# DLRM tower: ninth table on the one-hot path, written-out stage plan, final product moved to another PSUM bank, layer 2 split by halves, PE warm-up

A Trainium2 kernel in raw Bass, reviewed for correctness before it was run.

## The reference

~~~python
import numpy as np
import jax
import jax.numpy as jnp
def _softmax(x, axis=-1):
    return jax.nn.softmax(x, axis=axis)
def _gelu(x):
    return jax.nn.gelu(x, approximate=True)
def _silu(x):
    return jax.nn.silu(x)
def _sigmoid(x):
    return jax.nn.sigmoid(x)
def _layernorm(x, axis=-1, eps=1e-05):
    m = jnp.mean(x, axis=axis, keepdims=True)
    v = jnp.var(x, axis=axis, keepdims=True)
    return (x - m) / jnp.sqrt(v + eps)
def _scatter_add(tgt, idx, src, axis=0):
    return tgt.at[idx].add(src)
def _segment_sum(src, seg, n):
    return jax.ops.segment_sum(src, seg, n)
kernel_name = 'mk_dlrm_tower_d1_rec_r8_a82f13'
def setup_inputs(seed: int=0):
    np.random.seed(seed)
    _w = jnp.asarray
    def _rec_inputs():
        import jax
        import jax.numpy as jnp
        _tk = jax.random.key(seed)
        ids = jnp.stack([jax.random.randint(jax.random.fold_in(_tk, 200 + f), (512,), 0, v, jnp.int32) for f, v in enumerate([1250, 12500, 125000, 1000, 12500, 1000, 1000, 1250, 12500, 1250, 1000, 1000, 1000, 1000, 12500, 1250, 1000, 12500, 12500, 12500, 1000, 1000, 1000, 12500, 1250, 1000])], axis=1)
        tbl_0 = 0.05 * jax.random.normal(jax.random.fold_in(_tk, 500 + 0), (1250, 128), jnp.float32)
        tbl_1 = 0.05 * jax.random.normal(jax.random.fold_in(_tk, 500 + 1), (12500, 128), jnp.float32)
        tbl_2 = 0.05 * jax.random.normal(jax.random.fold_in(_tk, 500 + 2), (125000, 128), jnp.float32)
        tbl_3 = 0.05 * jax.random.normal(jax.random.fold_in(_tk, 500 + 3), (1000, 128), jnp.float32)
        tbl_4 = 0.05 * jax.random.normal(jax.random.fold_in(_tk, 500 + 4), (12500, 128), jnp.float32)
        tbl_5 = 0.05 * jax.random.normal(jax.random.fold_in(_tk, 500 + 5), (1000, 128), jnp.float32)
        tbl_6 = 0.05 * jax.random.normal(jax.random.fold_in(_tk, 500 + 6), (1000, 128), jnp.float32)
        tbl_7 = 0.05 * jax.random.normal(jax.random.fold_in(_tk, 500 + 7), (1250, 128), jnp.float32)
        tbl_8 = 0.05 * jax.random.normal(jax.random.fold_in(_tk, 500 + 8), (12500, 128), jnp.float32)
        tbl_9 = 0.05 * jax.random.normal(jax.random.fold_in(_tk, 500 + 9), (1250, 128), jnp.float32)
        tbl_10 = 0.05 * jax.random.normal(jax.random.fold_in(_tk, 500 + 10), (1000, 128), jnp.float32)
        tbl_11 = 0.05 * jax.random.normal(jax.random.fold_in(_tk, 500 + 11), (1000, 128), jnp.float32)
        tbl_12 = 0.05 * jax.random.normal(jax.random.fold_in(_tk, 500 + 12), (1000, 128), jnp.float32)
        tbl_13 = 0.05 * jax.random.normal(jax.random.fold_in(_tk, 500 + 13), (1000, 128), jnp.float32)
        tbl_14 = 0.05 * jax.random.normal(jax.random.fold_in(_tk, 500 + 14), (12500, 128), jnp.float32)
        tbl_15 = 0.05 * jax.random.normal(jax.random.fold_in(_tk, 500 + 15), (1250, 128), jnp.float32)
        tbl_16 = 0.05 * jax.random.normal(jax.random.fold_in(_tk, 500 + 16), (1000, 128), jnp.float32)
        tbl_17 = 0.05 * jax.random.normal(jax.random.fold_in(_tk, 500 + 17), (12500, 128), jnp.float32)
        tbl_18 = 0.05 * jax.random.normal(jax.random.fold_in(_tk, 500 + 18), (12500, 128), jnp.float32)
        tbl_19 = 0.05 * jax.random.normal(jax.random.fold_in(_tk, 500 + 19), (12500, 128), jnp.float32)
        tbl_20 = 0.05 * jax.random.normal(jax.random.fold_in(_tk, 500 + 20), (1000, 128), jnp.float32)
        tbl_21 = 0.05 * jax.random.normal(jax.random.fold_in(_tk, 500 + 21), (1000, 128), jnp.float32)
        tbl_22 = 0.05 * jax.random.normal(jax.random.fold_in(_tk, 500 + 22), (1000, 128), jnp.float32)
        tbl_23 = 0.05 * jax.random.normal(jax.random.fold_in(_tk, 500 + 23), (12500, 128), jnp.float32)
        tbl_24 = 0.05 * jax.random.normal(jax.random.fold_in(_tk, 500 + 24), (1250, 128), jnp.float32)
        tbl_25 = 0.05 * jax.random.normal(jax.random.fold_in(_tk, 500 + 25), (1000, 128), jnp.float32)
        _rk = jax.random.fold_in(_tk, 7)
        r_dense_features = -0.000520686 + 1.00062 * jax.random.normal(jax.random.fold_in(_rk, 101), (512, 128), jnp.float32)
        W_top1 = 0.0405887 * jax.random.normal(jax.random.fold_in(_tk, 801), (607, 512), jnp.float32)
        W_top2 = 0.0441942 * jax.random.normal(jax.random.fold_in(_tk, 802), (512, 256), jnp.float32)
        W_top3 = 0.0625 * jax.random.normal(jax.random.fold_in(_tk, 803), (256, 1), jnp.float32)
        b_top1 = jnp.zeros((512,), jnp.float32)
        b_top2 = jnp.zeros((256,), jnp.float32)
        return (r_dense_features, ids, tbl_0, tbl_1, tbl_2, tbl_3, tbl_4, tbl_5, tbl_6, tbl_7, tbl_8, tbl_9, tbl_10, tbl_11, tbl_12, tbl_13, tbl_14, tbl_15, tbl_16, tbl_17, tbl_18, tbl_19, tbl_20, tbl_21, tbl_22, tbl_23, tbl_24, tbl_25, W_top1, b_top1, W_top2, b_top2, W_top3)
    r_dense_features, ids, tbl_0, tbl_1, tbl_2, tbl_3, tbl_4, tbl_5, tbl_6, tbl_7, tbl_8, tbl_9, tbl_10, tbl_11, tbl_12, tbl_13, tbl_14, tbl_15, tbl_16, tbl_17, tbl_18, tbl_19, tbl_20, tbl_21, tbl_22, tbl_23, tbl_24, tbl_25, W_top1, b_top1, W_top2, b_top2, W_top3 = _rec_inputs()
    def _L0_rec_setup():
        import jax, jax.numpy as jnp
        import numpy as np
        NUM_SPARSE = 26
        EMBED_DIM = 128
        BATCH = 2048
        key = jax.random.key(seed)
        k1, k2 = jax.random.split(key)
        dense_features = jax.random.normal(k1, (BATCH, EMBED_DIM), dtype=jnp.float32)
        sparse_features = jax.random.normal(k2, (BATCH, NUM_SPARSE, EMBED_DIM), dtype=jnp.float32)
        return {'dense_features': dense_features, 'sparse_features': sparse_features}
    _L0_rec_all = _L0_rec_setup()
    _L0_rec_in = {k: v for k, v in _L0_rec_all.items() if k in ()}
    del _L0_rec_all
    return {'r_dense_features': r_dense_features, 'ids': ids, 'tbl_0': tbl_0, 'tbl_1': tbl_1, 'tbl_2': tbl_2, 'tbl_3': tbl_3, 'tbl_4': tbl_4, 'tbl_5': tbl_5, 'tbl_6': tbl_6, 'tbl_7': tbl_7, 'tbl_8': tbl_8, 'tbl_9': tbl_9, 'tbl_10': tbl_10, 'tbl_11': tbl_11, 'tbl_12': tbl_12, 'tbl_13': tbl_13, 'tbl_14': tbl_14, 'tbl_15': tbl_15, 'tbl_16': tbl_16, 'tbl_17': tbl_17, 'tbl_18': tbl_18, 'tbl_19': tbl_19, 'tbl_20': tbl_20, 'tbl_21': tbl_21, 'tbl_22': tbl_22, 'tbl_23': tbl_23, 'tbl_24': tbl_24, 'tbl_25': tbl_25, 'W_top1': W_top1, 'b_top1': b_top1, 'W_top2': W_top2, 'b_top2': b_top2, 'W_top3': W_top3}
def reference(r_dense_features, ids, tbl_0, tbl_1, tbl_2, tbl_3, tbl_4, tbl_5, tbl_6, tbl_7, tbl_8, tbl_9, tbl_10, tbl_11, tbl_12, tbl_13, tbl_14, tbl_15, tbl_16, tbl_17, tbl_18, tbl_19, tbl_20, tbl_21, tbl_22, tbl_23, tbl_24, tbl_25, W_top1, b_top1, W_top2, b_top2, W_top3):
    import jax
    import jax.numpy as jnp
    def _L0_rec_ref(dense_features, sparse_features):
        import jax, jax.numpy as jnp
        import numpy as np
        NUM_SPARSE = 26
        EMBED_DIM = 128
        BATCH = 2048
        F = NUM_SPARSE + 1
        combined = jnp.concatenate([dense_features[:, None, :], sparse_features], axis=1)
        interactions = jnp.einsum('bfd,bgd->bfg', combined, combined)
        iu, ju = jnp.triu_indices(F, k=1)
        interactions_flat = interactions[:, iu, ju]
        return jnp.concatenate([dense_features, interactions_flat], axis=1)
    e = jnp.stack([tbl_0[ids[:, 0]], tbl_1[ids[:, 1]], tbl_2[ids[:, 2]], tbl_3[ids[:, 3]], tbl_4[ids[:, 4]], tbl_5[ids[:, 5]], tbl_6[ids[:, 6]], tbl_7[ids[:, 7]], tbl_8[ids[:, 8]], tbl_9[ids[:, 9]], tbl_10[ids[:, 10]], tbl_11[ids[:, 11]], tbl_12[ids[:, 12]], tbl_13[ids[:, 13]], tbl_14[ids[:, 14]], tbl_15[ids[:, 15]], tbl_16[ids[:, 16]], tbl_17[ids[:, 17]], tbl_18[ids[:, 18]], tbl_19[ids[:, 19]], tbl_20[ids[:, 20]], tbl_21[ids[:, 21]], tbl_22[ids[:, 22]], tbl_23[ids[:, 23]], tbl_24[ids[:, 24]], tbl_25[ids[:, 25]]], axis=1)
    z = _L0_rec_ref(r_dense_features, e)
    z = z.reshape(z.shape[0], -1)
    h = jnp.concatenate([z, r_dense_features], axis=1)
    h = jnp.maximum(h @ W_top1 + b_top1, 0.0)
    h = jnp.maximum(h @ W_top2 + b_top2, 0.0)
    y = h @ W_top3
    return y
_drawn_inputs = setup_inputs
def setup_inputs(seed=0):
    import zlib
    import numpy as np
    out = dict(_drawn_inputs(seed))
    spreads = {'b_top1': (0.0, 0.1), 'b_top2': (0.0, 0.1)}
    factors = {}
    for name, (base, spread) in spreads.items():
        noise = np.random.default_rng([zlib.crc32(name.encode()), seed]).standard_normal(out[name].shape)
        drawn = base * np.exp(spread * noise) if base else spread * noise
        out[name] = jnp.asarray(drawn.astype(out[name].dtype))
    for name, factor in factors.items():
        out[name] = (out[name] * factor).astype(out[name].dtype)
    return out
~~~

## The kernel before

This version passed the check below.

~~~python
from contextlib import ExitStack
import concourse.bass as bass
from concourse import mybir
B, D, NS = 512, 128, 26
P = 128
NF = NS + 1
NT = B // P
SLOTS = 32
NPAIR = NF * (NF - 1) // 2
PAIR0 = [a * (NF - 1) - a * (a - 1) // 2 for a in range(NF)]
NM = 4
NBLK = (NF - 1 + NM - 1) // NM
NA = NM * NBLK
BW = [NF - 1 - NM * n for n in range(NBLK - 1)]
B0 = [sum(BW[:n]) for n in range(NBLK - 1)]
KP = sum(BW)
DQ = D // NM
LAST = ((1, NM * (NBLK - 1), 1), (2, NM * (NBLK - 1), 2))
assert KP + DQ == P and sum(x[2] for x in LAST) == 3 and NF == NM * (NBLK - 1) + 3
C_BANK = ((0, 3, 6), (1, 2, 4, 5))
H1, H2 = 512, 256
UH = H1 // P // 2
HOT = (3, 5, 6, 10, 11, 12, 13, 20)
NH = len(HOT)
COLD = tuple(f for f in range(NS) if f not in HOT)
HROWS, HC = 125, 8
NG = P // 4
GB = NG // 2
PB = 4
PER_LOOKUP_SEM = 4
TILE_SLOTS = (0,) + tuple(f + 1 for f in COLD)
USES = [TILE_SLOTS[i:i + PB] for i in range(0, len(TILE_SLOTS), PB)]
NU = len(USES)
NPH = NH // 2
STEPS = NPH * HC
SPLITS = [(0, 1), (1, 1), (2, 2)] + [(q, 4) for q in range(4, STEPS, 4)]
HI_AHEAD = 4
TAB_RING, PART_RING, OH_RING = 2, 8, 4
EARLY = {23 + 2 * n: n for n in range(NU - 1)}
LEAD = (0, 1, 2)
assert NH % 2 == 0 and max(EARLY) < STEPS
def splits_before(q):
    return len([1 for first, _ in SPLITS if first <= q])
def runs(slots):
    out = []
    for i, s in enumerate(slots):
        if out and out[-1][0] + out[-1][1] == s:
            out[-1][1] += 1
        else:
            out.append([s, 1, i])
    return out
def schedule():
    for q in range(STEPS):
        yield "hot", None, q
        if q in EARLY:
            yield "features", 0, EARLY[q]
    for t in range(NT + 1):
        if t == 0:
            front = [("features", 0, NU - 1), ("gram", 0, 0), ("features", 1, 0), ("features", 1, 1), ("gram", 0, 1)]
        elif t < NT:
            front = [("features", t, n) for n in range(2 if t == 1 else 0, NU)] + [("gram", t, 0), ("gram", t, 1)]
        else:
            front = []
        if t > 0:
            back = [(x, t - 1, None) for x in ("pairs", "zT", "layer1", "layer2", "layer3")]
        else:
            back = []
        lead = LEAD[min(t, 2)]
        for i in range(max(len(front), len(back) + lead)):
            yield from front[i:i + 1]
            if i >= lead:
                yield from back[i - lead:i - lead + 1]
def build(nc, dense, ids, idsT, tables, W1, b1, W2, b2, W3, out):
    fp32, fp32r, i32 = mybir.dt.float32, mybir.dt.float32r, mybir.dt.int32
    ALU, ACT = mybir.AluOpType, mybir.ActivationFunctionType
    with ExitStack() as ctx:
        def sb(name, shape, dt=fp32):
            return ctx.enter_context(nc.sbuf_tensor(name, shape, dt))
        def bank(name):
            return ctx.enter_context(nc.psum_tensor(name, [P, 512], fp32))
        def sem(name):
            return ctx.enter_context(nc.semaphore(name))
        ident = sb("ident", [P, P])
        row_of = sb("row_of", [HROWS, HC])
        warm = sb("warm", [HROWS, 1])
        idx = sb("idx", [P, NT, NS], i32)
        idb = sb("idb", [HROWS, NH, B], i32)
        rows = sb("rows", [P, NT, len(COLD), D])
        dn = sb("dn", [P, NT, D])
        tab = sb("tab", [HROWS, TAB_RING, 2, HC * D])
        tab_hi = sb("tab_hi", [HROWS, PART_RING, 2, D], fp32r)
        tab_lo = sb("tab_lo", [HROWS, PART_RING, 2, D], fp32r)
        onehot = sb("onehot", [HROWS, OH_RING, 2, B], fp32r)
        xT = sb("xT", [P, NT, P, SLOTS])
        gram = sb("gram", [P, NA, NG])
        zs = sb("zs", [P, NT, 4, P])
        zT = sb("zT", [P, NM, P])
        w1 = sb("w1", [P, NM, H1])
        w1b = sb("w1b", [P, NM, H1])
        w2 = sb("w2", [P, H1 // P, H2])
        w3 = sb("w3", [P, H2 // P])
        bias1 = sb("bias1", [P, H1 // P])
        bias2 = sb("bias2", [P, H2 // P])
        h1 = sb("h1", [P, H1 // P, P])
        h2 = sb("h2", [P, H2 // P, P])
        y = sb("y", [1, B])
        pA = [bank("pA0"), bank("pA1")]
        pG = [bank("pG0"), bank("pG1")]
        pC = [bank("pC0"), bank("pC1")]
        pZ = [bank("pZ0"), bank("pZ1")]
        pHot = [pG, pC]
        pL1, pL2, pY = pC, pZ, pZ[1]
        s_idx, s_dn, s_wgt = sem("s_idx"), sem("s_dn"), sem("s_wgt")
        s_idb = [sem(f"s_idb{k}") for k in range(NH)]
        s_tab = [sem(f"s_tab{h}") for h in range(NH)]
        NL = (len(COLD) + PER_LOOKUP_SEM - 1) // PER_LOOKUP_SEM
        s_rows = [[sem(f"s_rows{t}_{n}") for n in range(NL)] for t in range(NT)]
        s_const = sem("s_const")
        s_pad = sem("s_pad")
        s_zd = sem("s_zd")
        s_w1s = sem("s_w1s")
        s_hi, s_lo = sem("s_hi"), sem("s_lo")
        s_oh = sem("s_oh")
        s_oh_used = sem("s_oh_used")
        hot_free = sem("hot_free")
        a_full = [sem("a_full0"), sem("a_full1")]
        a_free = [sem("a_free0"), sem("a_free1")]
        g_full = [sem("g_full0"), sem("g_full1")]
        g_free = [sem("g_free0"), sem("g_free1")]
        c_full = [sem("c_full0"), sem("c_full1")]
        c_free = [sem("c_free0"), sem("c_free1")]
        s_first = sem("s_first")
        z_full, z_free = [sem("z_full0"), sem("z_full1")], [sem("z_free0"), sem("z_free1")]
        s_zero = sem("s_zero")
        l1_full, l1_free = [sem("l1_full0"), sem("l1_full1")], [sem("l1_free0"), sem("l1_free1")]
        l2_full, l2_free = [sem("l2_full0"), sem("l2_full1")], [sem("l2_free0"), sem("l2_free1")]
        s_y, s_yr = sem("s_y"), sem("s_yr")
        s_out = sem("s_out")
        def evacuate_features(eng, copy, j, t, n):
            v = t * NU + n
            eng.wait_ge(a_full[j], v // 2 + 1)
            for first, count, at in runs(USES[n]):
                last = copy(xT[:, t, :, first:first + count].rearrange("p c f -> p f c"),
                            pA[j][:, at * P:(at + count) * P].rearrange("p (f c) -> p f c", f=count))
            last.then_inc(a_free[j], 1)
        def split_view(first, count, buf):
            r = first % PART_RING
            return buf[:, r:r + count, :, :].rearrange("p c i d -> p i c d")
        def split_tab(first, count):
            c = first % HC
            return tab[:, first // HC % TAB_RING, :, c * D:(c + count) * D].rearrange("p i (c d) -> p i c d", d=D)
        def evacuate_hot(eng, copy, pair, i):
            eng.wait_ge(s_oh_used, HC * (pair + 1))
            slot = HOT[2 * pair + i] + 1
            copy(xT[:, :, :, slot].rearrange("p t c -> p (t c)"), pHot[pair % 2][i][:, :]).then_inc(hot_free, 1)
        def evacuate_gram(eng, copy, j, t):
            eng.wait_ge(g_full[j], t + 1)
            if t:
                for i in range(2):
                    eng.wait_ge(c_full[i], t)
            copy(gram[:, :, j * GB:(j + 1) * GB],
                 pG[j][:, 0:GB * NA].rearrange("p (g a) -> p a g", g=GB)).then_inc(g_free[j], 1)
        def evacuate_pairs(eng, copy, j, t):
            eng.wait_ge(c_full[j], t + 1)
            for i, n in enumerate(C_BANK[j]):
                src = pC[j][:, i * P:(i + 1) * P].rearrange("p (q b) -> p q b", q=4)
                if n < NBLK - 1:
                    last = copy(zs[:, t, :, B0[n]:B0[n] + BW[n]], src[:, :, NM * n + 1:NF])
                    if n == 0:
                        last.then_inc(s_first, 1)
                else:
                    eng.wait_ge(s_first, t + 1)
                    for m, b0, count in LAST:
                        rng = slice(m * NG, (m + 1) * NG)
                        last = copy(zs[rng, t, :, 0:count], src[rng, :, b0:b0 + count])
            last.then_inc(c_free[j], 1)
        def evacuate_zT(eng, copy, j, t):
            eng.wait_ge(z_full[j], t + 1)
            if t:
                eng.wait_ge(l1_full[1], t)
            copy(zT[:, :, 2 * j * NG:2 * (j + 1) * NG].rearrange("p m (q g) -> p m q g", q=2),
                 pZ[j][:, 0:2 * P].rearrange("p (q m g) -> p m q g", q=2, m=NM)).then_inc(z_free[j], 1)
        def evacuate_layer1(eng, relu, j, t):
            eng.wait_ge(l1_full[j], t + 1)
            if t:
                eng.wait_ge(l2_full[1], t)
            for i in range(UH):
                n = j * UH + i
                last = relu(h1[:, n, :], pL1[j][:, i * P:(i + 1) * P], bias1[:, n:n + 1])
            last.then_inc(l1_free[j], 1)
        def evacuate_layer2(eng, relu, j, t):
            eng.wait_ge(l2_full[j], t + 1)
            if t:
                eng.wait_ge(s_y, t)
            relu(h2[:, j, :], pL2[j][:, 0:P], bias2[:, j:j + 1]).then_inc(l2_free[j], 1)
        block = ctx.enter_context(nc.Block())
        @block.sync
        def _(sp):
            def load_pair(p):
                if p >= TAB_RING:
                    sp.wait_ge(s_lo, splits_before((p - TAB_RING + 1) * HC - 1))
                for half in range(2):
                    for i in range(2):
                        cols = slice(half * HC // 2 * D, (half + 1) * HC // 2 * D)
                        sp.dma_start(tab[:, p % TAB_RING, i, cols],
                                     tables[HOT[2 * p + i]].rearrange("(p c) d -> p (c d)", c=HC)[:, cols]
                                     ).then_inc(s_tab[2 * p + half], 16)
            def load_hot_ids(p):
                for k in (2 * p, 2 * p + 1):
                    sp.dma_start(idb[:, k, :], idsT[HOT[k], :].partition_broadcast(HROWS)).then_inc(s_idb[k], 16)
            sp.dma_start(idx[:, :, :], ids.rearrange("(t c) f -> c t f", t=NT)).then_inc(s_idx, 16)
            load_hot_ids(0)
            load_pair(0)
            load_pair(1)
            load_hot_ids(1)
            load_pair(2)
            load_hot_ids(2)
            load_hot_ids(3)
            sp.dma_start(dn[:, :, :], dense.rearrange("(t c) d -> c t d", t=NT)).then_inc(s_dn, 16)
            load_pair(3)
            for m in range(NM):
                sp.dma_start(zs[m * NG:(m + 1) * NG, :, :, KP:P],
                             dense[:, m * DQ:(m + 1) * DQ].rearrange("(t q g) i -> g t q i", t=NT, q=4)).then_inc(s_zd, 16)
            sp.wait_ge(s_zero, 1)
            for i, dst in enumerate((w1, w1b)):
                r = i * (D + NPAIR)
                sp.dma_start(dst[KP:P, :, :], W1[r:r + D, :].rearrange("(m p) h -> p m h", m=NM)).then_inc(s_wgt, 16)
            for a in range(NM * (NBLK - 1)):
                n, m = divmod(a, NM)
                r, p = D + PAIR0[a], B0[n] + m
                sp.dma_start(w1[p:p + NF - 1 - a, m, :], W1[r:r + NF - 1 - a, :]).then_inc(s_wgt, 16)
            for m, b0, count in LAST:
                for i in range(count):
                    r = D + PAIR0[b0 + i] + NM * (NBLK - 1) + m - (b0 + i) - 1
                    sp.dma_start(w1[i:i + 1, m, :], W1[r:r + 1, :]).then_inc(s_wgt, 16)
            sp.dma_start(w2[:, :, :], W2.rearrange("(n p) m -> p n m", p=P)).then_inc(s_wgt, 16)
            with nc.allow_non_contiguous_dma(reason="three vectors of a few hundred numbers"):
                sp.dma_start(w3[:, :], W3.rearrange("(n p) o -> p (n o)", p=P)).then_inc(s_wgt, 16)
                sp.dma_start(bias1[:, :], b1.rearrange("(n p) -> p n", p=P)).then_inc(s_wgt, 16)
                sp.dma_start(bias2[:, :], b2.rearrange("(n p) -> p n", p=P)).then_inc(s_wgt, 16)
            sp.wait_ge(s_yr, NT)
            sp.dma_start(out.rearrange("(a n) o -> a (n o)", a=1), y[:, :]).then_inc(s_out, 16)
            sp.wait_ge(s_out, 16)
        WEIGHTS = 16 * (2 + NF - 1 - 2 + 3 + 4)
        @block.gpsimd
        def _(pool):
            nc.gpsimd.iota(row_of[:, :], [[1, HC]], base=0, channel_multiplier=HC,
                           allow_small_or_imprecise_dtypes=True).then_inc(s_const, 1)
            nc.gpsimd.memset(ident[:, :], 0.0).then_inc(s_const, 1)
            pool.wait_ge(s_const, 2)
            nc.gpsimd.affine_select(out=ident[:, :], in_=ident[:, :], compare_op=ALU.not_equal, fill=1.0,
                                    base=0, pattern=[[-1, P]], channel_multiplier=1).then_inc(s_const, 1)
            pool.wait_ge(s_idx, 16)
            for t in range(NT):
                for i, f in enumerate(COLD):
                    pool.indirect_dma_start(rows[:, t, i, :], None, tables[f],
                                            bass.IndirectOffsetOnAxis(ap=idx[:, t, f:f + 1], axis=0)
                                            ).then_inc(s_rows[t][i // PER_LOOKUP_SEM], 16)
        @block.scalar
        def _(act):
            copy = nc.scalar.copy
            def relu(dst, src, bias):
                return nc.scalar.activation(dst, src, ACT.Relu, bias=bias)
            def high_parts(first, count):
                act.wait_ge(s_tab[first * 2 // HC], 32)
                if first + count > PART_RING:
                    act.wait_ge(s_oh_used, first + count - PART_RING)
                copy(split_view(first, count, tab_hi), split_tab(first, count)).then_inc(s_hi, 1)
            act.wait_ge(s_const, 1)
            nc.scalar.activation(warm[:, :], row_of[:, 0:1], ACT.Relu)
            for first, count in SPLITS:
                if first < HI_AHEAD:
                    high_parts(first, count)
            for stage, t, n in schedule():
                if stage == "hot":
                    for first, count in SPLITS:
                        if first == n + HI_AHEAD:
                            high_parts(first, count)
                    if n % HC == 2 and n > HC:
                        for i in range(2):
                            evacuate_hot(act, copy, n // HC - 1, i)
                    elif n == STEPS - 1:
                        evacuate_hot(act, copy, NPH - 1, 0)
                elif stage == "features" and (t == 0 or (t * NU + n) % 2 == 0):
                    evacuate_features(act, copy, (t * NU + n) % 2, t, n)
                elif stage == "gram" and n == 0:
                    evacuate_gram(act, copy, 0, t)
                elif stage == "pairs":
                    evacuate_pairs(act, copy, 0, t)
                elif stage == "zT":
                    evacuate_zT(act, copy, 0, t)
                elif stage == "layer1":
                    if t == 0:
                        act.wait_ge(s_wgt, WEIGHTS)
                    evacuate_layer1(act, relu, 0, t)
                elif stage == "layer2":
                    evacuate_layer2(act, relu, 0, t)
                elif stage == "layer3":
                    act.wait_ge(s_y, t + 1)
                    copy(y[0:1, t * P:(t + 1) * P], pY[0:1, 0:P]).then_inc(s_yr, 1)
        @block.vector
        def _(dve):
            copy = nc.vector.tensor_copy
            def relu(dst, src, bias):
                return nc.vector.tensor_scalar(dst, src, bias, 0.0, ALU.add, ALU.max)
            nc.vector.memset(xT[:, :, :, NF:SLOTS], 0.0).then_inc(s_pad, 1)
            nc.vector.memset(w1[:, :, :], 0.0).then_inc(s_zero, 1)
            dve.wait_ge(s_const, 1)
            def low_parts(first, count):
                dve.wait_ge(s_hi, splits_before(first))
                nc.vector.tensor_tensor(split_view(first, count, tab_lo), split_tab(first, count),
                                        split_view(first, count, tab_hi).bitcast(fp32), ALU.subtract).then_inc(s_lo, 1)
            def one_hot(q):
                pair, c = divmod(q, HC)
                if c == 0:
                    for k in (2 * pair, 2 * pair + 1):
                        dve.wait_ge(s_idb[k], 16)
                if q >= OH_RING:
                    dve.wait_ge(s_oh_used, q - OH_RING + 1)
                nc.vector.tensor_scalar(onehot[:, q % OH_RING, :, :], idb[:, 2 * pair:2 * pair + 2, :],
                                        row_of[:, c:c + 1], None, ALU.is_equal).then_inc(s_oh, 1)
            for stage, t, n in schedule():
                if stage == "hot":
                    one_hot(n)
                    for first, count in SPLITS:
                        if first == n:
                            low_parts(first, count)
                    if n == STEPS - 1:
                        evacuate_hot(dve, copy, n // HC, 1)
                elif stage == "gram" and t == 0 and n == 0:
                    dve.wait_ge(s_wgt, WEIGHTS)
                    nc.vector.tensor_tensor(w1[KP:P, :, :], w1[KP:P, :, :], w1b[KP:P, :, :], ALU.add).then_inc(s_w1s, 1)
                elif stage == "features" and t and (t * NU + n) % 2 == 1:
                    evacuate_features(dve, copy, 1, t, n)
                elif stage == "gram" and n == 1:
                    evacuate_gram(dve, copy, 1, t)
                elif stage == "pairs":
                    evacuate_pairs(dve, copy, 1, t)
                elif stage == "zT":
                    evacuate_zT(dve, copy, 1, t)
                elif stage == "layer1":
                    evacuate_layer1(dve, relu, 1, t)
                elif stage == "layer2":
                    evacuate_layer2(dve, relu, 1, t)
        @block.tensor
        def _(pe):
            mm, tr = nc.tensor.matmul, nc.tensor.transpose
            def hot(q):
                pair, c = divmod(q, HC)
                if c == 0 and pair >= 2:
                    pe.wait_ge(hot_free, 2 * (pair - 1))
                pe.wait_ge(s_lo, splits_before(q))
                pe.wait_ge(s_oh, q + 1)
                for i in range(2):
                    for part, tp in enumerate((tab_hi, tab_lo)):
                        last = mm(pHot[pair % 2][i][:, :], tp[:, q % PART_RING, i, :],
                                  onehot[:, q % OH_RING, i, :],
                                  start=(c + part == 0), stop=(c == HC - 1 and part == 1))
                last.then_inc(s_oh_used, 1)
            def features(t, n):
                v = t * NU + n
                if v == 0:
                    pe.wait_ge(s_const, 3)
                    pe.wait_ge(s_dn, 16)
                if v >= 2:
                    pe.wait_ge(a_free[v % 2], v // 2)
                for i, slot in enumerate(USES[n]):
                    if slot == 0:
                        src = dn[:, t, :]
                    else:
                        m = COLD.index(slot - 1)
                        if m % PER_LOOKUP_SEM == 0:
                            cnt = min(PER_LOOKUP_SEM, len(COLD) - m)
                            pe.wait_ge(s_rows[t][m // PER_LOOKUP_SEM], 16 * cnt)
                        src = rows[:, t, m, :]
                    last = tr(pA[v % 2][:, i * P:(i + 1) * P], src, ident[:, :])
                last.then_inc(a_full[v % 2], 1)
            def grams(t, j):
                if t == 0:
                    pe.wait_ge(s_pad, 1)
                    pe.wait_ge(hot_free, NH)
                for i in range(2):
                    pe.wait_ge(a_free[i], ((t + 1) * NU + 1 - i) // 2)
                if t:
                    pe.wait_ge(g_free[j], t)
                for i in range(GB):
                    for q in range(4):
                        x = xT[:, t, q * NG + j * GB + i, :]
                        last = mm(pG[j][q * 32:(q + 1) * 32, i * NA:(i + 1) * NA], x, x[:, 0:NA],
                                  start=True, stop=True)
                last.then_inc(g_full[j], 1)
            def pairs(t):
                for j in range(2):
                    pe.wait_ge(g_free[j], t + 1)
                for j in range(2):
                    if t:
                        pe.wait_ge(l1_free[j], t)
                    for i, n in enumerate(C_BANK[j]):
                        last = tr(pC[j][:, i * P:(i + 1) * P],
                                  gram[:, n * NM:(n + 1) * NM, :].rearrange("p m g -> p (m g)"), ident[:, :])
                    last.then_inc(c_full[j], 1)
            def pairs_to_partitions(t):
                for j in range(2):
                    pe.wait_ge(c_free[j], t + 1)
                if t:
                    pe.wait_ge(s_yr, t)
                else:
                    pe.wait_ge(s_zd, 16 * NM)
                for j in range(2):
                    for i in range(2):
                        last = tr(pZ[j][:, i * P:(i + 1) * P], zs[:, t, 2 * j + i, :], ident[:, :])
                    last.then_inc(z_full[j], 1)
            def layer1(t):
                if t == 0:
                    pe.wait_ge(s_wgt, WEIGHTS)
                    pe.wait_ge(s_w1s, 1)
                for j in range(2):
                    pe.wait_ge(z_free[j], t + 1)
                for n in range(H1 // P):
                    cols, at = slice(n * P, (n + 1) * P), slice(n % UH * P, (n % UH + 1) * P)
                    for m in range(NM):
                        last = mm(pL1[n // UH][:, at], w1[:, m, cols], zT[:, m, :],
                                  start=(m == 0), stop=(m == NM - 1))
                    if n % UH == UH - 1:
                        last.then_inc(l1_full[n // UH], 1)
            def layer2(t):
                for n in range(H2 // P):
                    for k in range(H1 // P):
                        if n == 0 and k % UH == 0:
                            pe.wait_ge(l1_free[k // UH], t + 1)
                        last = mm(pL2[n][:, 0:P], w2[:, k, n * P:(n + 1) * P], h1[:, k, :],
                                  start=(k == 0), stop=(k == H1 // P - 1))
                    last.then_inc(l2_full[n], 1)
            def layer3(t):
                for k in reversed(range(H2 // P)):
                    pe.wait_ge(l2_free[k], t + 1)
                    last = mm(pY[0:1, 0:P], w3[:, k:k + 1], h2[:, k, :],
                              start=(k == H2 // P - 1), stop=(k == 0))
                last.then_inc(s_y, 1)
            for stage, t, n in schedule():
                if stage == "hot":
                    hot(n)
                elif stage == "features":
                    features(t, n)
                elif stage == "gram":
                    grams(t, n)
                elif stage == "pairs":
                    pairs(t)
                elif stage == "zT":
                    pairs_to_partitions(t)
                elif stage == "layer1":
                    layer1(t)
                elif stage == "layer2":
                    layer2(t)
                elif stage == "layer3":
                    layer3(t)
_INS = ["r_dense_features", "ids"] + [f"tbl_{i}" for i in range(NS)] + ["W_top1", "b_top1", "W_top2", "b_top2", "W_top3"]
def kernel(**inputs):
    import numpy as np
    import concourse.bacc as bacc
    from concourse.bass_utils import run_bass_kernel_spmd as run
    nc = bacc.Bacc("TRN2", target_bir_lowering=False, num_devices=1)
    arrays, aps = {}, {}
    for name in _INS + ["ids_T"]:
        a = np.ascontiguousarray(inputs["ids"].T if name == "ids_T" else inputs[name])
        arrays["in_" + name] = a
        aps[name] = nc.dram_tensor("in_" + name, a.shape, mybir.dt.from_np(a.dtype), kind="ExternalInput").ap()
    out = nc.dram_tensor("out", (B, 1), mybir.dt.float32, kind="ExternalOutput").ap()
    build(nc, aps["r_dense_features"], aps["ids"], aps["ids_T"], [aps[f"tbl_{i}"] for i in range(NS)],
          aps["W_top1"], aps["b_top1"], aps["W_top2"], aps["b_top2"], aps["W_top3"], out)
    return run(nc, [arrays], core_ids=[0]).results[0]["out"]
~~~

## The change

Table 21, which has 1000 rows, moves from row-by-row indirect lookups to the one-hot matmul path. That path now accepts an odd number of tables through `tables_of`, so its fifth pass carries a single table. The stage order after the hot phase becomes an explicit `PLAN`. `pY` moves to `pC[0]`, and the wait for the output copy moves from `zT` to `pairs`. Layer 2 starts on the first half of `h1` while the second half is still being evacuated. Ten identity matmuls at the start raise the PE clock while the first tables load.

~~~diff
--- before.py
+++ after.py
@@ -19,9 +19,9 @@
 assert KP + DQ == P and sum(x[2] for x in LAST) == 3 and NF == NM * (NBLK - 1) + 3
 C_BANK = ((0, 3, 6), (1, 2, 4, 5))
 H1, H2 = 512, 256
 UH = H1 // P // 2
-HOT = (3, 5, 6, 10, 11, 12, 13, 20)
+HOT = (3, 5, 6, 10, 11, 12, 13, 20, 21)
 NH = len(HOT)
 COLD = tuple(f for f in range(NS) if f not in HOT)
 HROWS, HC = 125, 8
 NG = P // 4
@@ -30,16 +30,23 @@
 PER_LOOKUP_SEM = 4
 TILE_SLOTS = (0,) + tuple(f + 1 for f in COLD)
 USES = [TILE_SLOTS[i:i + PB] for i in range(0, len(TILE_SLOTS), PB)]
 NU = len(USES)
-NPH = NH // 2
+NPH = (NH + 1) // 2
 STEPS = NPH * HC
 SPLITS = [(0, 1), (1, 1), (2, 2)] + [(q, 4) for q in range(4, STEPS, 4)]
 HI_AHEAD = 4
 TAB_RING, PART_RING, OH_RING = 2, 8, 4
-EARLY = {23 + 2 * n: n for n in range(NU - 1)}
-LEAD = (0, 1, 2)
-assert NH % 2 == 0 and max(EARLY) < STEPS
+EARLY = {30 + 2 * n: n for n in range(NU - 1)}
+WARM_UP = 10
+PLAN = ("F4 G0 N0 N1 G1",
+        "F2 F3 P F4 Z G0 1 G1 2 3",
+        "F0 F1 F2 P F3 Z F4 1 G0 2 G1 3",
+        "F0 F1 F2 P F3 Z 1 F4 G0 2 G1 3",
+        "P Z 1 2 3")
+assert max(EARLY) < STEPS and NU == 5
+def tables_of(pair):
+    return range(2 * pair, min(2 * pair + 2, NH))
 def splits_before(q):
     return len([1 for first, _ in SPLITS if first <= q])
 def runs(slots):
     out = []
@@ -53,24 +60,17 @@
     for q in range(STEPS):
         yield "hot", None, q
         if q in EARLY:
             yield "features", 0, EARLY[q]
-    for t in range(NT + 1):
-        if t == 0:
-            front = [("features", 0, NU - 1), ("gram", 0, 0), ("features", 1, 0), ("features", 1, 1), ("gram", 0, 1)]
-        elif t < NT:
-            front = [("features", t, n) for n in range(2 if t == 1 else 0, NU)] + [("gram", t, 0), ("gram", t, 1)]
-        else:
-            front = []
-        if t > 0:
-            back = [(x, t - 1, None) for x in ("pairs", "zT", "layer1", "layer2", "layer3")]
-        else:
-            back = []
-        lead = LEAD[min(t, 2)]
-        for i in range(max(len(front), len(back) + lead)):
-            yield from front[i:i + 1]
-            if i >= lead:
-                yield from back[i - lead:i - lead + 1]
+    stages = {"F": "features", "G": "gram", "P": "pairs", "Z": "zT", "1": "layer1", "2": "layer2", "3": "layer3"}
+    for t, plan in enumerate(PLAN):
+        for word in plan.split():
+            if word[0] == "N":
+                yield "features", t + 1, int(word[1])
+            elif word[0] in "FG":
+                yield stages[word[0]], t, int(word[1])
+            else:
+                yield stages[word[0]], t - 1, None
 def build(nc, dense, ids, idsT, tables, W1, b1, W2, b2, W3, out):
     fp32, fp32r, i32 = mybir.dt.float32, mybir.dt.float32r, mybir.dt.int32
     ALU, ACT = mybir.AluOpType, mybir.ActivationFunctionType
     with ExitStack() as ctx:
@@ -108,12 +108,12 @@
         pG = [bank("pG0"), bank("pG1")]
         pC = [bank("pC0"), bank("pC1")]
         pZ = [bank("pZ0"), bank("pZ1")]
         pHot = [pG, pC]
-        pL1, pL2, pY = pC, pZ, pZ[1]
+        pL1, pL2, pY = pC, pZ, pC[0]
         s_idx, s_dn, s_wgt = sem("s_idx"), sem("s_dn"), sem("s_wgt")
         s_idb = [sem(f"s_idb{k}") for k in range(NH)]
-        s_tab = [sem(f"s_tab{h}") for h in range(NH)]
+        s_tab = [sem(f"s_tab{h}") for h in range(2 * NPH)]
         NL = (len(COLD) + PER_LOOKUP_SEM - 1) // PER_LOOKUP_SEM
         s_rows = [[sem(f"s_rows{t}_{n}") for n in range(NL)] for t in range(NT)]
         s_const = sem("s_const")
         s_pad = sem("s_pad")
@@ -144,12 +144,13 @@
                             pA[j][:, at * P:(at + count) * P].rearrange("p (f c) -> p f c", f=count))
             last.then_inc(a_free[j], 1)
         def split_view(first, count, buf):
             r = first % PART_RING
-            return buf[:, r:r + count, :, :].rearrange("p c i d -> p i c d")
+            return buf[:, r:r + count, 0:len(tables_of(first // HC)), :].rearrange("p c i d -> p i c d")
         def split_tab(first, count):
             c = first % HC
-            return tab[:, first // HC % TAB_RING, :, c * D:(c + count) * D].rearrange("p i (c d) -> p i c d", d=D)
+            n = len(tables_of(first // HC))
+            return tab[:, first // HC % TAB_RING, 0:n, c * D:(c + count) * D].rearrange("p i (c d) -> p i c d", d=D)
         def evacuate_hot(eng, copy, pair, i):
             eng.wait_ge(s_oh_used, HC * (pair + 1))
             slot = HOT[2 * pair + i] + 1
             copy(xT[:, :, :, slot].rearrange("p t c -> p (t c)"), pHot[pair % 2][i][:, :]).then_inc(hot_free, 1)
@@ -199,26 +200,28 @@
             def load_pair(p):
                 if p >= TAB_RING:
                     sp.wait_ge(s_lo, splits_before((p - TAB_RING + 1) * HC - 1))
                 for half in range(2):
-                    for i in range(2):
+                    for i in range(len(tables_of(p))):
                         cols = slice(half * HC // 2 * D, (half + 1) * HC // 2 * D)
                         sp.dma_start(tab[:, p % TAB_RING, i, cols],
                                      tables[HOT[2 * p + i]].rearrange("(p c) d -> p (c d)", c=HC)[:, cols]
                                      ).then_inc(s_tab[2 * p + half], 16)
             def load_hot_ids(p):
-                for k in (2 * p, 2 * p + 1):
+                for k in tables_of(p):
                     sp.dma_start(idb[:, k, :], idsT[HOT[k], :].partition_broadcast(HROWS)).then_inc(s_idb[k], 16)
             sp.dma_start(idx[:, :, :], ids.rearrange("(t c) f -> c t f", t=NT)).then_inc(s_idx, 16)
             load_hot_ids(0)
             load_pair(0)
             load_pair(1)
             load_hot_ids(1)
             load_pair(2)
             load_hot_ids(2)
-            load_hot_ids(3)
+            for p in range(3, NPH):
+                load_hot_ids(p)
             sp.dma_start(dn[:, :, :], dense.rearrange("(t c) d -> c t d", t=NT)).then_inc(s_dn, 16)
-            load_pair(3)
+            for p in range(3, NPH):
+                load_pair(p)
             for m in range(NM):
                 sp.dma_start(zs[m * NG:(m + 1) * NG, :, :, KP:P],
                              dense[:, m * DQ:(m + 1) * DQ].rearrange("(t q g) i -> g t q i", t=NT, q=4)).then_inc(s_zd, 16)
             sp.wait_ge(s_zero, 1)
@@ -261,9 +264,9 @@
             copy = nc.scalar.copy
             def relu(dst, src, bias):
                 return nc.scalar.activation(dst, src, ACT.Relu, bias=bias)
             def high_parts(first, count):
-                act.wait_ge(s_tab[first * 2 // HC], 32)
+                act.wait_ge(s_tab[first * 2 // HC], 16 * len(tables_of(first // HC)))
                 if first + count > PART_RING:
                     act.wait_ge(s_oh_used, first + count - PART_RING)
                 copy(split_view(first, count, tab_hi), split_tab(first, count)).then_inc(s_hi, 1)
             act.wait_ge(s_const, 1)
@@ -276,9 +279,9 @@
                     for first, count in SPLITS:
                         if first == n + HI_AHEAD:
                             high_parts(first, count)
                     if n % HC == 2 and n > HC:
-                        for i in range(2):
+                        for i in range(len(tables_of(n // HC - 1))):
                             evacuate_hot(act, copy, n // HC - 1, i)
                     elif n == STEPS - 1:
                         evacuate_hot(act, copy, NPH - 1, 0)
                 elif stage == "features" and (t == 0 or (t * NU + n) % 2 == 0):
@@ -312,21 +315,22 @@
                                         split_view(first, count, tab_hi).bitcast(fp32), ALU.subtract).then_inc(s_lo, 1)
             def one_hot(q):
                 pair, c = divmod(q, HC)
                 if c == 0:
-                    for k in (2 * pair, 2 * pair + 1):
+                    for k in tables_of(pair):
                         dve.wait_ge(s_idb[k], 16)
                 if q >= OH_RING:
                     dve.wait_ge(s_oh_used, q - OH_RING + 1)
-                nc.vector.tensor_scalar(onehot[:, q % OH_RING, :, :], idb[:, 2 * pair:2 * pair + 2, :],
+                ks = tables_of(pair)
+                nc.vector.tensor_scalar(onehot[:, q % OH_RING, 0:len(ks), :], idb[:, ks[0]:ks[-1] + 1, :],
                                         row_of[:, c:c + 1], None, ALU.is_equal).then_inc(s_oh, 1)
             for stage, t, n in schedule():
                 if stage == "hot":
                     one_hot(n)
                     for first, count in SPLITS:
                         if first == n:
                             low_parts(first, count)
-                    if n == STEPS - 1:
+                    if n == STEPS - 1 and len(tables_of(n // HC)) == 2:
                         evacuate_hot(dve, copy, n // HC, 1)
                 elif stage == "gram" and t == 0 and n == 0:
                     dve.wait_ge(s_wgt, WEIGHTS)
                     nc.vector.tensor_tensor(w1[KP:P, :, :], w1[KP:P, :, :], w1b[KP:P, :, :], ALU.add).then_inc(s_w1s, 1)
@@ -350,18 +354,17 @@
                 if c == 0 and pair >= 2:
                     pe.wait_ge(hot_free, 2 * (pair - 1))
                 pe.wait_ge(s_lo, splits_before(q))
                 pe.wait_ge(s_oh, q + 1)
-                for i in range(2):
+                for i in range(len(tables_of(pair))):
                     for part, tp in enumerate((tab_hi, tab_lo)):
                         last = mm(pHot[pair % 2][i][:, :], tp[:, q % PART_RING, i, :],
                                   onehot[:, q % OH_RING, i, :],
                                   start=(c + part == 0), stop=(c == HC - 1 and part == 1))
                 last.then_inc(s_oh_used, 1)
             def features(t, n):
                 v = t * NU + n
                 if v == 0:
-                    pe.wait_ge(s_const, 3)
                     pe.wait_ge(s_dn, 16)
                 if v >= 2:
                     pe.wait_ge(a_free[v % 2], v // 2)
                 for i, slot in enumerate(USES[n]):
@@ -393,18 +396,19 @@
                 for j in range(2):
                     pe.wait_ge(g_free[j], t + 1)
                 for j in range(2):
                     if t:
-                        pe.wait_ge(l1_free[j], t)
+                        pe.wait_ge((s_yr, l1_free[1])[j], t)
                     for i, n in enumerate(C_BANK[j]):
                         last = tr(pC[j][:, i * P:(i + 1) * P],
                                   gram[:, n * NM:(n + 1) * NM, :].rearrange("p m g -> p (m g)"), ident[:, :])
                     last.then_inc(c_full[j], 1)
             def pairs_to_partitions(t):
                 for j in range(2):
                     pe.wait_ge(c_free[j], t + 1)
                 if t:
-                    pe.wait_ge(s_yr, t)
+                    for j in range(2):
+                        pe.wait_ge(l2_free[j], t)
                 else:
                     pe.wait_ge(s_zd, 16 * NM)
                 for j in range(2):
                     for i in range(2):
@@ -423,21 +427,24 @@
                                   start=(m == 0), stop=(m == NM - 1))
                     if n % UH == UH - 1:
                         last.then_inc(l1_full[n // UH], 1)
             def layer2(t):
-                for n in range(H2 // P):
-                    for k in range(H1 // P):
-                        if n == 0 and k % UH == 0:
-                            pe.wait_ge(l1_free[k // UH], t + 1)
-                        last = mm(pL2[n][:, 0:P], w2[:, k, n * P:(n + 1) * P], h1[:, k, :],
-                                  start=(k == 0), stop=(k == H1 // P - 1))
-                    last.then_inc(l2_full[n], 1)
+                for half in range(2):
+                    pe.wait_ge(l1_free[half], t + 1)
+                    for n in range(H2 // P):
+                        for k in range(half * UH, (half + 1) * UH):
+                            last = mm(pL2[n][:, 0:P], w2[:, k, n * P:(n + 1) * P], h1[:, k, :],
+                                      start=(k == 0), stop=(k == H1 // P - 1))
+                        if half:
+                            last.then_inc(l2_full[n], 1)
             def layer3(t):
-                for k in reversed(range(H2 // P)):
+                for k in range(H2 // P):
                     pe.wait_ge(l2_free[k], t + 1)
-                    last = mm(pY[0:1, 0:P], w3[:, k:k + 1], h2[:, k, :],
-                              start=(k == H2 // P - 1), stop=(k == 0))
+                    last = mm(pY[0:1, 0:P], w3[:, k:k + 1], h2[:, k, :], start=(k == 0), stop=(k == H2 // P - 1))
                 last.then_inc(s_y, 1)
+            pe.wait_ge(s_const, 3)
+            for _ in range(WARM_UP):
+                mm(pA[0][:, 0:P], ident[:, :], ident[:, :], start=True, stop=True)
             for stage, t, n in schedule():
                 if stage == "hot":
                     hot(n)
                 elif stage == "features":
~~~

## The check

The check is the build for the chip, then a run in the instruction-level simulator with its race detector on. The run must end, and the outputs must be finite and agree with the reference within bounds. The ways it can end:

A. it passes
B. a data race: two accesses to the same memory (SBUF, PSUM or DRAM) that nothing orders, a PSUM bank conflict among them
C. a semaphore race: a wait that different increments can meet, or an increment or clear that is not ordered with a wait and can change what the wait sees
D. deadlock or hang: instructions wait on each other for ever, whether the build finds the cycle, the simulator stops, or the run times out
E. NaN or inf turns up in an output or on the way
F. wrong values: finite, but they differ from the reference by more than the check allows
G. a read of memory that was never written or still holds another tile's data, or an access out of bounds
H. the build refuses the kernel: no space, an operand or instruction that the hardware rules do not allow, or a check of the builder such as low-precision accumulation
I. the chip stops the program with an error

## The review, before the run

**Constants.** `NH` is 9, `COLD` has 17 entries, `TILE_SLOTS` 18, `NU` 5, `NPH` 5 and `STEPS` 40. `EARLY` is 30, 32, 34, 36. Table 21 has 1000 = 125·8 rows. Slot 22 leaves the cold runs, so cold and hot slots still cover 0 to 26 once each.

**Space.** `idb` grows by 2048 bytes per partition and `rows` shrinks by 2048, so the SBUF total is unchanged at about 205.5 KiB. About 80 semaphores are used. PSUM still has eight banks.

**Half-filled last pass.** Pair 4 has `tables_of(4) = range(8, 9)`.
- `s_tab[8]` and `s_tab[9]` each get 16, and `high_parts` waits for `16 * len(tables_of(...))` = 16.
- `split_view` and `split_tab` both give [125, 1, 4, 128]. The one-hot output and `idb[:, 8:9, :]` are both [125, 1, 512].
- PE loops over `len(tables_of(pair))`, so the unwritten or stale `i = 1` halves are never read.
- `hot_free` gets 2·4 from ACT at steps 10, 18, 26 and 34, then 1 at step 39; DVE skips its copy. The total is 9, which is what `pe.wait_ge(hot_free, NH)` needs. ACT is now its only incrementer.
- Pair 4 reuses `pG[0]` after `hot_free >= 6`, which covers pair 2.

**Rings.** `load_pair(4)` waits for `s_lo >= splits_before(23)` = 8, the low part of (20,4). That also implies the ACT reads of the slot. `high_parts(32,4)` waits for `s_oh_used >= 28`, and its slots last held steps 24 to 27. `high_parts(36,4)` waits for 32.

**Progress in the hot phase.** The SP wait in `load_pair(4)` now sits before the `zs` and weight loads. It clears at step 20, and nobody needs `s_zd` or `s_wgt` until after step 39. `dn` is issued before `load_pair(3)` and `load_pair(4)`. ACT at step 32 needs hot 31, which follows `features(0,0)`; that needs only `dn` and gathered rows.

**Cold lookups.** The last group of `s_rows` holds one lookup: `cnt = min(4, 17 - 16)` = 1, a wait for 16.

**Plan.** Plans 1 and 2 reproduce the old order; plan 3 moves layer 1 ahead of F4. Each stage occurs once per tile. PE, ACT and DVE walk the same sequence, and every wait of one on another is met by the same stage or by earlier work. In plan 3, `features(3,4)` has v = 19 and needs `a_free[1] >= 9`, the evacuation of v = 17. `gram(t)` still follows `pairs(t-1)`, as the `c_full` wait in `evacuate_gram` needs.

**`pY` in `pC[0]`.** This deserves the least trust.
- `layer3(t)` overwrites layer 1 results there. PE has already passed `pe.wait_ge(l1_free[half], t + 1)`, so ACT has finished reading.
- The next writer is `pairs(t+1)`, held by `s_yr` through `(s_yr, l1_free[1])[j]`. At most features lie between, in `pA`.
- `pC[1]` is held by `l1_free[1]`.
- `zT` reuses `pZ` after both `l2_free`, the last readers now that `pY` has left.

**Layer 2.** The two open groups lie in different banks, `pZ[0]` and `pZ[1]`, so neither `start` clears the other's bits, per the Trainium skill's "PSUM — Partial Sum Buffer". `l2_full[n]` rises only in the second half. `l2_full[1]` is still on the last matmul, so the `h1` reuse guard holds. Layer 3 starts at k = 0 and stops at k = 1, each behind its `l2_free`; `h2` reuse waits for `s_y`.

**Warm-up.** `ident` is complete at `s_const >= 3`, and that wait now precedes all PE work. The ten writes to `pA[0]` and the first transposes are ordered on PE; the Trainium skill's "TensorE: Matmul & The Clock Gate" states that matmuls complete in program order. Nobody reads the bank before `a_full[0]`. A detector that demanded a semaphore there would be the remaining risk.

**Numerics.** Table 21 uses the same high/low split as its neighbours. Layers 2 and 3 keep their sums, with layer 3's order reversed.

Chances: A 92%, B 3%, C 1%, D 1%, E 0.5%, F 1%, G 0.5%, H 1%, I 0%.
Forecast: A.

## The result

The version passed the check.

## Which parts matter

Each of these was run through the same check:

- the change without its part at lines 265 to 316 (from `act.wait_ge(s_tab[first * 2 // HC], 32)`) of the kernel before: was refused by the build ("IndexError: list index out of range /   line 476, in kernel: build(nc, aps["r_dense_features"], aps["ids"], aps["ids_T"], [aps[f"tbl_{i}"] for i in range(NS)], /   line 304, in build: @block.vector")
- the change without its part at lines 363 to 440 (from `pe.wait_ge(s_const, 3)`) of the kernel before: failed with a data race ("PsumBankConflict: PSUM bank conflict (core 0): PE WRITE(pC0) and the earlier Activation READ(pC0) both use PSUM bank 4, partitions 0-31, and nothing orders them: the earlier instruction is Activation instruction #57 and engine PE is only synchronized with Activation instructions through #56. Two engines may not access one 2048-byte PSUM bank within the same 32-partition quadrant at the same time, reads included and whether or not their bytes overlap (here partitions 0-0 on Activation and 0-127 on PE): the bank is one single-ported RAM per partition and t")

## Why

**The output bank.** The change moves `pY` to `pC[0]`, so one bank now serves pairs, layer 1 and the final product within a tile. In code order, `layer3(t-1)` on PE writes partition 0 of `pC[0]`. ACT then reads it with `copy(y[0:1, t * P:(t + 1) * P], pY[0:1, 0:P]).then_inc(s_yr, 1)`. PE next overwrites the bank with the transposes of `pairs(t)`. At t = 2 and t = 3, what orders that write after ACT's read is `pe.wait_ge((s_yr, l1_free[1])[j], t)` at j = 0. At t = 1 the order is already there: `features(2, 2)` comes before `pairs(1)` and waits for `a_free[0]` at 6, an ACT evacuation that follows the `y` copy of tile 0.

The run without the part at lines 363 to 440 decides this. It restores `pe.wait_ge(l1_free[j], t)` in `pairs` but keeps `pY` in `pC[0]`. `l1_free[0]` covers only the layer 1 read, and the old `pe.wait_ge(s_yr, t)` stands in `pairs_to_partitions`, one stage too late. The detector reports "PE WRITE(pC0) and the earlier Activation READ(pC0)", with "partitions 0-0 on Activation and 0-127 on PE". Among ACT's reads of that bank, only the `y` copy covers partition 0 alone.

**The neighbouring waits carry less.** The `l1_free[1]` wait for `pC[1]` is already met: `layer2(t-1)` waited on PE for both `l1_free[half]` at t. The two `l2_free` waits in `pairs_to_partitions` are also already met, because `layer3(t-1)` waited for both at t. They state the dependence but add no order of their own. This is read from the code, not run.

**The odd pass.** With nine tables, pass 4 holds one, and `tables_of(4)` is `range(8, 9)`. The run without the part at lines 265 to 316 restores `for k in (2 * pair, 2 * pair + 1):`. The build stops in `@block.vector` with "IndexError: list index out of range". This fits `s_idb[9]` in a list of nine, reached at step 32.

The same part restores the old wait for 32 on `s_tab`. Pass 4 raises `s_tab[8]` and `s_tab[9]` by only 16 each, so ACT would wait for ever. That is not run, since the build stopped first. The changed loop in ACT's hot evacuation always yields two there: steps 10, 18, 26 and 34 concern passes 0 to 3, all full.

**Counts.** `hot_free` reaches 4·2 + 1 = 9 = `NH`, and DVE's last copy is guarded by `len(tables_of(n // HC)) == 2`. Without that guard `HOT[9]` would be indexed (not run). In the last pass PE, DVE and ACT all touch only table index 0, so the stale or unwritten half is never read.

**Layer 2 by halves.** Two accumulation groups are open together, but in `pZ[0]` and `pZ[1]`. Had both lain in one bank, the second `start` would have cleared the first group's written-bits (not run). `if half:` keeps each `l2_full[n]` behind the last matmul of its bank; `l2_full[1]`, on the last matmul of all, protects `h1` against the next tile's layer 1 evacuation.

**Layer 3 order.** Starting at k = 0 is safe because `pY` left `pZ[1]`. The last reader of `pC[0]` was the layer 1 evacuation, covered by `l1_free[0]` in `layer2`.

**What stays open.** The second run reverts the warm-up, both layer rewrites and three sets of waits together, and shows only its first conflict. No run isolates the warm-up, the layer 2 split or the new plan. Their safety rests on the passing run and on reading.

## On a chip

The pass does not show whether ten warm-up matmuls raise the PE clock: the Trainium skill's "TensorE: Matmul & The Clock Gate" makes that a matter of about 3.4 µs of activity in a free-running window, so it can vary from run to run. Speed on the chip and the numerical agreement of the high/low fp32r products there are not shown by anything above.

## The review in hindsight

The forecast was right, and the place given least trust, `pY` in `pC[0]`, is the one a left-out run turned into a PSUM bank conflict. The deciding step was finding the next writer of that bank, `pairs(t+1)`, and tying it to `s_yr` through `(s_yr, l1_free[1])[j]`. The counts of `s_tab` (16, not 32) and `hot_free` (9) closed the odd pass.

One thing the review left unsaid: it says `pC[1]` "is held by `l1_free[1]`" and that `zT` reuses `pZ` "after both `l2_free`". The order is real, but PE had already waited for those values in `layer2` and `layer3` of the previous tile. Of the changed bank-reuse waits in `pairs` and `pairs_to_partitions`, only the `s_yr` one carries new order, and that for `pairs(2)` and `pairs(3)`. Separating the two kinds would have shown that among these waits one line bears the risk of the bank move.

## What to carry to other kernels

When a result moves to another PSUM bank, find the next writer of the new bank and check that it waits for the last reader there; a wait left at the old bank's reuse point can come one stage too late, as the run with the old PE waits showed. The conflict counts per bank and 32-partition quadrant, so a read of one partition is enough to collide with a full-height write. When a paired loop gets an odd member, check every index, semaphore total and wait in the last trip: the run with the old pair loop failed on an index at build time.
